# A change to a kernel

A Trainium2 kernel in raw Bass. Each change is traced through the code before it is run; then its result is given, and at the end why.

## The inputs

From the reference program:

~~~python
kernel_name = 'mk_prb_d4_jaxref_r8_6b454a'
~~~

The reference program's inputs, by name, type and shape:

~~~text
L0_attn_query: float32 [16, 256, 128]
L0_attn_Wq: float32 [128, 128]
L0_attn_bq: float32 [128]
L0_attn_Wk: float32 [128, 128]
L0_attn_bk: float32 [128]
L0_attn_Wv: float32 [128, 128]
L0_attn_bv: float32 [128]
L0_attn_Wo: float32 [128, 128]
L0_attn_bo: float32 [128]
L0_ffn_w12: float32 [8, 512, 128]
L0_ffn_w3: float32 [8, 128, 256]
L0_ffn_gate_w: float32 [8, 128]
L1_attn_u: float32 [128]
L1_attn_w: float32 [128]
L1_attn_tmk: float32 [128]
L1_attn_tmv: float32 [128]
L1_attn_tmr: float32 [128]
L1_attn_Wk: float32 [128, 128]
L1_attn_Wv: float32 [128, 128]
L1_attn_Wr: float32 [128, 128]
L1_attn_Wo: float32 [128, 128]
L1_attn_bo: float32 [128]
L1_ffn_gate_W: float32 [128, 8]
L1_ffn_gate_b: float32 [8]
L1_ffn_expert_W: float32 [8, 128, 128]
L1_ffn_expert_b: float32 [8, 128]
L2_attn_Wq: float32 [1024, 128]
L2_attn_Wk: float32 [1024, 128]
L2_attn_Wv: float32 [1024, 128]
L2_attn_Wa: float32 [1024, 128]
L2_attn_ba: float32 [1024]
L2_attn_Wb: float32 [16, 128]
L2_attn_bb: float32 [16]
L2_attn_Wg: float32 [16, 128]
L2_attn_bg: float32 [16]
L2_attn_WaR: float32 [1024, 128]
L2_attn_baR: float32 [1024]
L2_attn_Wo: float32 [128, 1024]
L2_attn_ln_w: float32 [128]
L2_attn_ln_b: float32 [128]
L2_ffn_n1_w: float32 [128]
L2_ffn_n2_w: float32 [128]
L2_ffn_wq: float32 [128, 128]
L2_ffn_wk: float32 [128, 128]
L2_ffn_wv: float32 [128, 128]
L2_ffn_wo: float32 [128, 128]
L2_ffn_qn_w: float32 [8]
L2_ffn_kn_w: float32 [8]
L2_ffn_gate_w: float32 [4, 128]
L2_ffn_e0_up: float32 [256, 128]
L2_ffn_e0_down: float32 [128, 256]
L2_ffn_e1_w1: float32 [256, 128]
L2_ffn_e1_w2: float32 [256, 128]
L2_ffn_e1_down: float32 [128, 256]
L2_ffn_e2_l1: float32 [256, 128]
L2_ffn_e2_l2: float32 [256, 256]
L2_ffn_e2_l3: float32 [256, 256]
L2_ffn_e2_l4: float32 [128, 256]
L2_ffn_e3_down: float32 [128, 128]
L2_ffn_e3_up: float32 [256, 128]
L2_ffn_e3_out: float32 [128, 256]
L3_attn_Wq: float32 [128, 1024]
L3_attn_Wk: float32 [128, 1024]
L3_attn_Wv: float32 [128, 1024]
L3_attn_Wf: float32 [128, 1024]
L3_attn_Wb: float32 [128, 16]
L3_attn_A_log: float32 [16]
L3_attn_dt_bias: float32 [1024]
L3_attn_Wg: float32 [128, 1024]
L3_attn_bg: float32 [1024]
L3_attn_Wo: float32 [1024, 128]
L3_attn_norm_w: float32 [64]
L3_ffn_Wqkv: float32 [6, 128, 3072]
L3_ffn_q_scale: float32 [6, 64]
L3_ffn_k_scale: float32 [6, 64]
L3_ffn_Wo: float32 [6, 1024, 128]
L3_ffn_ln_g: float32 [6, 128]
L3_ffn_ln_b: float32 [6, 128]
L3_ffn_W1: float32 [6, 128, 682]
L3_ffn_b1: float32 [6, 682]
L3_ffn_W2: float32 [6, 341, 128]
L3_ffn_b2: float32 [6, 128]
~~~

## The kernel

This version passes the check below. Parts that the changes do not touch are left out, as marked.

~~~python
from contextlib import ExitStack
import concourse.bass as bass
from concourse import mybir
import numpy as np
F32 = mybir.dt.float32
U32 = mybir.dt.uint32
ALU = mybir.AluOpType
ACT = mybir.ActivationFunctionType
AX = mybir.AxisListType.X
P = 128
B, T, D = 16, 256, 128
N = B * T
BLK = 512
# ... lines 14 to 17 left out
HD = 64
INNER = HEADS * HD
PAIRS = HEADS // 2
# ... lines 21 to 34 left out
    def sb(self, name, shape, dt=F32):
        return self.ctx.enter_context(self.nc.sbuf_tensor(f"{self.name}_{name}", shape, dt))
# ... lines 37 to 42 left out
class Chain:
    def __init__(self, eng, sem, per_turn=0, turn=0):
        self.eng, self.sem, self.per_turn, self.turn, self.n = eng, sem, per_turn, turn, 0
    def link(self, ins):
        ins.then_inc(self.sem, 1)
# ... lines 48 to 55 left out
class Pack:
    def __init__(self):
        self.at, self.n, self.rows = {}, 0, {}
    def add(self, name, rows, cols):
        self.at[name] = (self.n, rows, cols)
        self.n += cols
    def of(self, tile, name):
        a, rows, cols = self.at[name]
# ... lines 64 to 66 left out
    for name, rows, cols in pieces:
# ... lines 68 to 137 left out
def linear_attention(nc, g, w):
    W = lambda n: L0.of(w, n)
    with Stage(nc, "l0a") as st:
# ... lines 141 to 151 left out
        exp_ready, phi_ready, s_ready, masked = (st.sem(n) for n in ("exp_ready", "phi_ready", "s_ready", "masked"))
        numden_ready, ctx_ready, o_ready, added, dve_step = (
            st.sem(n) for n in ("numden_ready", "ctx_ready", "o_ready", "added", "dve_step"))
        with nc.Block() as blk:
            @blk.tensor
            def _(pe):
                with pe.Fori(0, B) as b:
# ... lines 159 to 167 left out
                    mm.then_inc(s_ready, 1)
# ... lines 169 to 174 left out
            def _(act):
                with act.Fori(0, B) as b:
                    act.wait_ge(added, b + 1)
                    nc.scalar.activation(xb[:], g.xn[:, bass.ds(b * T, T)], ACT.Copy).then_inc(xb_ready, 1)
# ... lines 179 to 183 left out
                    nc.scalar.activation(neg[:], neg[:], ACT.Exp).then_inc(exp_ready, 1)
            @blk.vector
            def _(dve):
                nc.vector.memset(kv[:, :, 2 * D:2 * D + 1], 1.0).then_inc(ones_set, 1)
                nc.vector.sem_inc(added, 1)
                dve.wait_ge(ones_set, 1)
                with dve.Fori(0, B) as b:
# ... lines 191 to 197 left out
                    dve.wait_ge(s_ready, b + 1)
# ... lines 199 to 208 left out
                    nc.vector.sem_inc(added, 1)
# ... lines 210 to 213 left out
    before = g.c("before%d" % E).rearrange("p (a e) -> p a e", a=1).to_broadcast([P, TILES, E * E])
# ... lines 215 to 222 left out
def gate(nc, g, name, act_t, wgate, bias_row, E, weigh, prob_t):
    with Stage(nc, name) as st:
# ... lines 225 to 228 left out
        rank, one = st.sb("rank", [P, TILES, E]), st.sb("one", [P, TILES, 1])
# ... lines 230 to 232 left out
        with nc.Block() as blk:
# ... lines 234 to 249 left out
            def _(act):
                act.wait_ge(exp_in, 1)
                nc.scalar.activation(s[:], s[:], ACT.Exp).then_inc(exp_out, 1)
            @blk.vector
            def _(dve):
# ... lines 255 to 259 left out
                for half in range(2):
                    dve.wait_ge(turned, half + 1)
# ... lines 262 to 338 left out
def wkv_attention(nc, g, w):
    W = lambda n: L1.of(w, n)
    with Stage(nc, "l1a") as st:
# ... lines 342 to 350 left out
        with nc.Block() as blk:
# ... lines 352 to 363 left out
            def _(act):
                with act.Fori(0, B) as i:
# ... lines 366 to 369 left out
                    nc.scalar.activation(e2[:], e2x[:], ACT.Exp).then_inc(exps_ready, 1)
            @blk.vector
            def _(dve):
# ... lines 373 to 376 left out
                with dve.Fori(0, B) as i:
# ... lines 378 to 381 left out
                    for n, t in enumerate(("tmk", "tmv", "tmr")):
                        ins = nc.vector.scalar_tensor_tensor(out=mix[:, n, :], in0=g.xn[:, bass.ds(i * T, T)], scalar=W(t),
                                                             in1=mix[:, n, :], op0=ALU.mult, op1=ALU.add)
                    ins.then_inc(mixed, 1)
# ... lines 386 to 422 left out
def linear_experts(nc, g, w, prob_t):
    EW = L1.of(w, "ew").rearrange("p (e n) -> p e n", e=8)
    with Stage(nc, "l1f") as st:
        pr_ps, o_ps = st.ps("pr_ps", [P, 2, BLK]), st.ps("o_ps", [P, BLK])
        xc = st.sb("xc", [P, 2, BLK])
        comb_ready, scaled, used, out_used, dve_step = (
            st.sem(n) for n in ("comb_ready", "scaled", "used", "out_used", "dve_step"))
        with nc.Block() as blk:
            @blk.tensor
            def _(pe):
                nc.tensor.sem_inc(used, 2)
                with pe.Fori(0, NBLK) as i:
                    pb = prob_t[:, block(i)]
                    def spread(e):
                        pe.wait_ge(scaled, i * 8 + e + 1)
# ... lines 438 to 442 left out
                    for e in range(8):
                        if e < 7:
                            spread(e + 1)
                        pe.wait_ge(scaled, i * 8 + e + 3)
                        nc.tensor.matmul(o_ps[:], EW[:, e, :], xc[:, e % 2, :], start=False, stop=(e == 7)).then_inc(used, 1)
            @blk.vector
            def _(dve):
                nc.vector.sem_inc(scaled, 2)
                nc.vector.sem_inc(out_used, 1)
                with dve.Fori(0, NBLK) as i:
                    c = Chain(dve, dve_step, 1, i)
                    for e in range(8):
                        dve.wait_ge(comb_ready, i * 8 + e + 1)
                        dve.wait_ge(used, i * 8 + e + 1)
                        nc.vector.tensor_tensor(xc[:, e % 2, :], g.xn[:, block(i)], pr_ps[:, e % 2, :],
                                                ALU.mult).then_inc(scaled, 1)
# ... lines 459 to 469 left out
def delta_attention(nc, g, dram):
    kept = nc.dram_tensor("xn_kept", (P, N), F32).ap()
    I32 = mybir.dt.int32
    with Stage(nc, "l2d") as st:
# ... lines 474 to 488 left out
        at = lambda n: arena[:, n * INNER:(n + 1) * INNER]
# ... lines 490 to 493 left out
        O = at(8)
# ... lines 495 to 498 left out
        A, AR = st.sb("A", [P, HEADS, 2, P]), st.sb("AR", [P, HEADS, P])
# ... lines 500 to 505 left out
        big = st.ps("big", [P, 8, BLK])
# ... lines 507 to 516 left out
        S = {n: st.sem(n) for n in names}
        split = lambda ap: ap.rearrange("p (f q d) -> p q f d", q=2, d=HD)
        even_odd = lambda a: big[:, a:a + 2, :].rearrange("p q (f d) -> p q f d", d=HD)
        time = lambda tile_, gi, ci: tile_.rearrange("p (b t) -> p b t", t=T)[:, bass.ds(gi * GB, GB), bass.ds(ci * CH, CH)]
        def tensor_tile(pe, t):
# ... lines 522 to 548 left out
            pe.wait_ge(S["ln_ready"], 2 * t + 1)
# ... lines 550 to 558 left out
            pe.wait_ge(S["ln_ready"], 2 * t + 2)
# ... lines 560 to 567 left out
            for p_ in range(PAIRS // 2):
# ... lines 569 to 571 left out
                for wv in range(2):
                    f = 2 * p_ + wv
                    for par in range(2):
                        rows = slice(par * HD, (par + 1) * HD)
# ... lines 576 to 601 left out
            def by_batch(bank0, h, src, m, state, stop):
                f, par = divmod(h, 2)
                rows = slice(par * HD, (par + 1) * HD)
# ... lines 605 to 618 left out
            pe.wait_ge(S["scaled"], t + 1)
# ... lines 620 to 644 left out
            def update(k_, u_, out):
                for h in range(HEADS):
                    f, par = divmod(h, 2)
                    for b in range(GB):
                        rows, cols = slice(32 * b, 32 * b + 32), slice(h * HD, (h + 1) * HD)
# ... lines 650 to 660 left out
            pe.wait_ge(S["ot_ready"], t + 1)
            for f in range(PAIRS):
                mm = nc.tensor.matmul(big[:, 6, 0:P], W("wo")[:, f * D:(f + 1) * D], OT[:, f, :], start=(f == 0), stop=(f == PAIRS - 1))
            mm.then_inc(S["y_ready"], 1)
        def scalar_tile(act, t, gi, ci):
            act.wait_ge(S["added"], t + 1)
            nc.scalar.activation(xt[:].rearrange("p (b t) -> p b t", t=CH), time(g.xn[:], gi, ci), ACT.Copy).then_inc(S["xt_ready"], 1)
            for u, dst in enumerate((kn, q, v[:])):
                act.wait_ge(S["proj_ready"], 7 * t + u + 1)
                nc.scalar.activation(dst, wide(2 * (u % 2)), ACT.Copy).then_inc(S["act_used"], 1)
                if u == 0:
                    act.wait_ge(S["act_used"], 3 * t + 1)
                    nc.scalar.activation(ep, kn, ACT.Square).then_inc(S["squared"], 1)
                    act.wait_ge(S["summed"], t + 1)
# ... lines 675 to 677 left out
            def decays(s):
                act.wait_ge(S["dve_used"], 4 * t + 2 * s + 1)
                nc.scalar.activation(ez, ez, ACT.Exp).then_inc(S["exp_done"], 1)
                act.wait_ge(S["exp_done"], 2 * t + s + 1)
                nc.scalar.activation(sp_, ez, ACT.Ln, bias=1.0).then_inc(S["ln_ready"], 1)
                act.wait_ge(S["dve_used"], 4 * t + 2 * s + 2)
                nc.scalar.activation(em, ep, ACT.Exp, scale=-1.0)
                nc.scalar.activation(ep, ep, ACT.Exp).then_inc(S["e_ready"], 1)
                act.wait_ge(S["ends_ready"], 2 * t + s + 1)
                nc.scalar.activation(er[:, s].rearrange("p f b k -> p (f b k)"), big[:, 7, 64 * s:64 * s + 64], ACT.Exp,
                                     scale=-1.0).then_inc(S["ends_used"], 1)
            def flips(n0, dsts):
                for n, dst in enumerate(dsts):
                    act.wait_ge(S["flipped"], 7 * t + n0 + n + 1)
                    nc.scalar.activation(dst, big[:, 4:6, :].rearrange("p c (f n) -> p (c f) n", n=P), ACT.Copy).then_inc(S["flip_used"], 1)
# ... lines 693 to 696 left out
            for p_ in range(PAIRS // 2):
                for l in range(4):
                    for wv in range(2):
# ... lines 700 to 706 left out
                        nc.scalar.activation(dst, src, ACT.Copy).then_inc(S["nl_moved"], 1)
            act.wait_ge(S["s2"], t + 1)
            nc.scalar.activation(U, wide(2), ACT.Copy).then_inc(S["u_ready"], 1)
            act.wait_ge(S["s5"], t + 1)
            nc.scalar.activation(UR, wide(2), ACT.Copy).then_inc(S["ur_ready"], 1)
            act.wait_ge(S["s6"], t + 1)
            for par in range(2):
                ins = nc.scalar.activation(split(O)[:, par], even_odd(4)[:, par], ACT.Copy)
            ins.then_inc(S["o_ready"], 1)
            act.wait_ge(S["o_flipped"], t + 1)
            nc.scalar.activation(OT, big[:, 6:8, :].rearrange("p c (f n) -> p (c f) n", n=P), ACT.Copy).then_inc(S["ot_ready"], 1)
# ... lines 718 to 725 left out
        def vector_tile(dve, t, gi, ci):
            c = Chain(dve, S["dve_step"], LINKS, t)
            dve.wait_ge(S["squared"], t + 1)
            nc.vector.tensor_reduce(ss[:], heads(ep), AX, ALU.add).then_inc(S["summed"], 1)
# ... lines 730 to 752 left out
            for s, state in enumerate((SS, RR)):
# ... lines 754 to 757 left out
                ins = nc.vector.tensor_tensor(flat, flat, fac[:, s].rearrange("p b f -> p (b f)").unsqueeze(2).to_broadcast([P, 32, HD]), ALU.mult)
            ins.then_inc(S["scaled"], 1)
            nc.vector.tensor_tensor(heads(X), heads(v[:]), by_head(bgm[:, 0, :]), ALU.mult)
            for p_ in range(PAIRS // 2):
                for wv in range(2):
# ... lines 763 to 765 left out
                    for par in range(2):
# ... lines 767 to 772 left out
                        ins = nc.vector.copy_predicated(AR[:, h, :], keep_r[:, 1, :], b[:, 1, :])
                    ins.then_inc(S["masked"], 1)
# ... lines 775 to 794 left out
            dve.wait_ge(S["y_ready"], t + 1)
            xs = time(g.x[:], gi, ci)
            c.link(nc.vector.tensor_tensor(xs, xs, big[:, 6, 0:P].rearrange("p (b t) -> p b t", t=CH), ALU.add))
            nc.vector.sem_inc(S["added"], 1)
            c.close()
        LINKS = 4 + 2 + 4 + 3 + 1
        with nc.Block() as blk:
# ... lines 802 to 819 left out
            def _(dve):
                for buf in (A, AR, NL):
                    ins = nc.vector.memset(buf[:], 0.0)
                nc.vector.sem_inc(S["added"], 1)
                ins.then_inc(S["zeroed"], 1)
# ... lines 825 to 841 left out
def rms_norm(nc, name, src, dst, mean_w, eps_col, weight):
    with Stage(nc, name) as st:
        sq, root = st.sb("sq", [P, 2, BLK]), st.sb("root", [P, 2, BLK])
        ms_ps = st.ps("ms", [P, 2, BLK])
        squared, ms_ready, root_ready, normed, step = (st.sem(n) for n in ("squared", "ms_ready", "root_ready", "normed", "step"))
        with nc.Block() as blk:
            @blk.tensor
            def _(pe):
                with pe.Fori(0, NBLK // 2) as i:
                    for k in range(2):
                        pe.wait_ge(squared, 2 * i + k + 1)
                        pe.wait_ge(root_ready, 2 * i + k + 1)
                        nc.tensor.matmul(ms_ps[:, k, :], mean_w, sq[:, k, :], start=True, stop=True).then_inc(ms_ready, 1)
            @blk.scalar
            def _(act):
                nc.scalar.sem_inc(root_ready, 2)
                with act.Fori(0, NBLK // 2) as i:
                    for k in range(2):
                        nc.scalar.activation(sq[:, k, :], src[:, block(2 * i + k)], ACT.Square).then_inc(squared, 1)
                    for k in range(2):
                        act.wait_ge(ms_ready, 2 * i + k + 1)
                        act.wait_ge(normed, 2 * i + k + 1)
                        nc.scalar.activation(root[:, k, :], ms_ps[:, k, :], ACT.Sqrt, bias=eps_col).then_inc(root_ready, 1)
            @blk.vector
            def _(dve):
                nc.vector.sem_inc(normed, 2)
                with dve.Fori(0, NBLK // 2) as i:
                    c = Chain(dve, step, 2, i)
                    for k in range(2):
                        dve.wait_ge(root_ready, 2 * i + k + 3)
# ... lines 872 to 875 left out
def causal_attention(nc, g, w, h):
    W = lambda n: L2F.of(w, n)
    with Stage(nc, "l2h") as st:
# ... lines 879 to 889 left out
        big = st.ps("big", [P, 8, BLK])
# ... lines 891 to 893 left out
        S = {n: st.sem(n) for n in names}
        with nc.Block() as blk:
            @blk.tensor
            def _(pe):
                pe.wait_ge(S["setup"], 1)
                with pe.Fori(0, B) as b:
# ... lines 900 to 902 left out
                    mm.then_inc(S["v_ready"], 1)
                    for j in range(QUADS):
# ... lines 905 to 910 left out
                        if j >= 2:
                            pe.wait_ge(S["root_ready"], QUADS * b + j - 1)
                        nc.tensor.matmul(big[:, 2 + j % 2, :], g.c("mean32"), sq[:, j % 2, :], start=True, stop=True).then_inc(S["ms_ready"], 1)
                    pe.wait_ge(S["normed"], QUADS * b + QUADS)
                    pe.wait_ge(S["v_moved"], b + 1)
                    def scores(n):
                        j, r = divmod(n, 4)
                        rows = slice(32 * r, 32 * r + 32)
# ... lines 919 to 923 left out
                        nc.tensor.matmul(big[:, r, 2 * P:3 * P], qk[rows, j, 0, P:T], qk[rows, j, 1, P:T], start=True, stop=False, tile_position=(32 * r, 0))
                        nc.tensor.matmul(big[:, r, 2 * P:3 * P], identb[:], maskb[:], start=False, stop=True).then_inc(S["s_ready"], 1)
# ... lines 926 to 955 left out
                    mm.then_inc(S["y_ready"], 1)
            @blk.scalar
            def _(act):
                with act.Fori(0, B) as b:
                    act.wait_ge(S["added"], b + 1)
                    nc.scalar.activation(hb[:], h[:, bass.ds(b * T, T)], ACT.Copy).then_inc(S["hb_ready"], 1)
                    act.wait_ge(S["v_ready"], b + 1)
                    nc.scalar.activation(v[:, :, :, 0:8], big[:, 7, 0:2 * P].rearrange("p (t h d) -> p t h d", t=2, d=8),
                                         ACT.Copy).then_inc(S["v_moved"], 1)
                    for j in range(QUADS):
# ... lines 966 to 968 left out
                        nc.scalar.activation(raw[:, j % 2, :], big[:, j % 2, :], ACT.Copy).then_inc(S["moved"], 1)
# ... lines 970 to 972 left out
                        nc.scalar.activation(root[:, j % 2, :], big[:, 2 + j % 2, :], ACT.Sqrt, bias=g.c("eps_rms")).then_inc(S["root_ready"], 1)
                    for n in range(HEADS):
# ... lines 975 to 977 left out
                        nc.scalar.activation(e[:, n % 4, 0:P], big[:, n % 4, 0:P], ACT.Exp, bias=mx[:, n % 4, 0:1], scale=8 ** -0.5)
                        nc.scalar.activation(e[:, n % 4, P:3 * P], big[:, n % 4, P:3 * P], ACT.Exp, bias=mx[:, n % 4, 1:2],
                                             scale=8 ** -0.5).then_inc(S["exp_ready"], 1)
# ... lines 981 to 983 left out
                        nc.scalar.activation(et[:, n % 2, :], big[:, 4 + n % 2, 0:3 * P], ACT.Copy).then_inc(S["et_ready"], 1)
            @blk.vector
            def _(dve):
                nc.vector.sem_inc(S["added"], 1)
# ... lines 988 to 991 left out
                with dve.Fori(0, B) as b:
                    c = Chain(dve, S["dve_step"], QUADS + 2 * HEADS + QUADS + 1, b)
                    for j in range(QUADS):
                        dve.wait_ge(S["root_ready"], QUADS * b + j + 1)
                        c.link(nc.vector.reciprocal(root[:, j % 2, :], root[:, j % 2, :]))
                        for n, wn in enumerate(("qn", "kn")):
                            cols = slice(n * T, (n + 1) * T)
                            ins = nc.vector.scalar_tensor_tensor(out=qk[:, j, n, :], in0=raw[:, j % 2, cols], scalar=W(wn),
                                                                 in1=root[:, j % 2, cols], op0=ALU.mult, op1=ALU.mult)
                        ins.then_inc(S["normed"], 1)
# ... lines 1002 to 1007 left out
                    for n in range(HEADS):
                        r = n % 4
                        dve.wait_ge(S["s_ready"], HEADS * b + n + 1)
# ... lines 1011 to 1019 left out
                    dve.wait_ge(S["y_ready"], b + 1)
                    for r in range(32, P, 32):
                        xs = g.xn[r:r + 32, bass.ds(b * T, T)]
                        ins = nc.vector.tensor_tensor(xs, xs, big[r:r + 32, 7, 0:T], ALU.add)
                    c.link(ins)
                    nc.vector.sem_inc(S["added"], 1)
# ... lines 1026 to 1044 left out
def mixed_experts(nc, g, w, xf, prob_t):
# ... lines 1046 to 1056 left out
    at = {c[0]: n for n, c in enumerate(CHUNKS)}
# ... lines 1058 to 1060 left out
    with Stage(nc, "l2m") as st:
        hid = st.sb("hid", [P, NC, BLK])
        big = st.ps("big", [P, 8, BLK])
        up_ready, hid_ready, scaled, used, spread, out_used, step = (
            st.sem(n) for n in ("up_ready", "hid_ready", "scaled", "used", "spread", "out_used", "step"))
        with nc.Block() as blk:
            @blk.tensor
            def _(pe):
                with pe.Fori(0, NBLK) as i:
                    def up(n):
# ... lines 1071 to 1074 left out
                        if name == "b1":
                            pe.wait_ge(scaled, NO * i + 3)
# ... lines 1077 to 1083 left out
                        if n in OUTS and OUTS.index(n) % 2 == 0:
                            e = OUTS.index(n) // 2
                            if e >= 2:
                                pe.wait_ge(scaled, NO * i + 2 * (e - 1))
                            nc.tensor.matmul(big[:, 6 + e % 2, :], g.c("pick8").rearrange("k (e m) -> k e m", e=8)[:, expert, :],
                                             prob_t[:, block(i)], start=True, stop=True).then_inc(spread, 1)
                    def down(m):
# ... lines 1091 to 1093 left out
                        pe.wait_ge(scaled, NO * i + m + 1)
# ... lines 1095 to 1114 left out
            def _(dve):
                nc.vector.sem_inc(out_used, 1)
                with dve.Fori(0, NBLK) as i:
                    c = Chain(dve, step, 2 + 1 + 1, i)
                    xs = g.x[:, block(i)]
                    for m, n in enumerate(OUTS):
# ... lines 1121 to 1124 left out
                        nc.vector.tensor_tensor(hid[:, n, :], hid[:, n, :], big[:, 6 + m // 2 % 2, :], ALU.mult).then_inc(scaled, 1)
                    c.link(nc.vector.tensor_tensor(xs, xs, g.xn[:, block(i)], ALU.add))
                    dve.wait_ge(used, NO * i + NO)
                    for r in range(32, P, 32):
                        xr = g.x[r:r + 32, block(i)]
                        ins = nc.vector.tensor_tensor(xr, xr, big[r:r + 32, 5, :], ALU.add)
                    c.link(ins)
# ... lines 1132 to 1134 left out
WINDOW = 32
# ... lines 1136 to 1139 left out
L3W = layout([("wq", P, INNER), ("wqr", P, INNER), ("wk", P, INNER), ("wkr", P, INNER), ("wv", P, INNER),
              ("wo", P, PAIRS * D), ("qs", P, 2), ("ks", P, 2)])
L3F = layout([("w1", P, 6 * P), ("b1", P, 6), ("w2", P, 3 * D), ("b2", P, 1), ("g", P, 1), ("b", P, 1)])
def decay_attention(nc, g, w):
    W = lambda n: L3A.of(w, n)
    with Stage(nc, "l3a") as st:
# ... lines 1146 to 1158 left out
        big = st.ps("big", [P, 8, BLK])
        nrm_ps = big[:, 4, 0:64].rearrange("p (t q h) -> p t q h", t=2, q=2)
        beta_ps = big[:, 5, 0:2 * HEADS].rearrange("p (t h) -> p t h", t=2)
        names = ("mask_arg", "mask_exp", "mask_done", "xb_ready", "proj_ready", "silu_ready", "sq_ready", "sq_used",
                 "nb_ready", "tok_ready", "tok_moved", "sqrt_ready", "scaled", "s_ready", "s_masked", "s_used",
                 "o_gated", "o_squared", "rms_arg", "rms_root", "o_normed", "turned", "ot_ready", "y_ready", "added",
                 "dve_step")
        S = {n: st.sem(n) for n in names}
# ... lines 1167 to 1173 left out
        def sums(pe, b, t, h):
            pe.wait_ge(S["s_masked"], 32 * b + t * HEADS + h + 3)
            for j in range(t + 1):
                mm = nc.tensor.matmul(big[:, 6 + h // 8, (h % 8) * HD:(h % 8 + 1) * HD], sc[:, h % 2, j * P:(j + 1) * P],
                                      v[:, j, h * HD:(h + 1) * HD], start=(j == 0), stop=(j == t))
            mm.then_inc(S["s_used"], 1)
        with nc.Block() as blk:
            @blk.tensor
            def _(pe):
                nc.tensor.sem_inc(S["s_used"], 2)
                nc.tensor.sem_inc(S["turned"], 1)
                with pe.Fori(0, B) as b:
# ... lines 1186 to 1198 left out
                    for t in range(2):
                        for n, (wn, sign, bias) in enumerate((("wv", None, None), ("wf", g.c("minus_row"), "dt"), ("wg", g.c("ones_row"), "bg"))):
                            u = t * 3 + n
                            pe.wait_ge(S["tok_moved"], b * 6 + u + 1)
                            for c in range(2):
                                cols = slice(c * BLK, (c + 1) * BLK)
# ... lines 1205 to 1209 left out
                    pe.wait_ge(S["scaled"], b + 1)
                    for t in range(2):
# ... lines 1212 to 1215 left out
                        for h in range(HEADS):
                            n = t * HEADS + h
                            r, f = (h % 2) * HD, h // 2
                            rows = slice(r, r + HD)
                            pe.wait_ge(S["s_masked"], 32 * b + n + 1)
                            for j in range(t + 1):
                                mm = nc.tensor.matmul(big[:, h % 2, j * P:(j + 1) * P], qk[rows, 1, f, j * P:(j + 1) * P],
                                                      qk[rows, 0, f, t * P:(t + 1) * P], start=True, stop=True)
                            mm.then_inc(S["s_ready"], 1)
# ... lines 1225 to 1231 left out
                        pe.wait_ge(S["ot_ready"], 2 * b + t + 1)
# ... lines 1233 to 1235 left out
                    mm.then_inc(S["y_ready"], 1)
            @blk.scalar
            def _(act):
                nc.scalar.activation(ealog[:], W("a_log"), ACT.Exp).then_inc(S["mask_arg"], 1)
                for h in range(HEADS):
                    act.wait_ge(S["mask_exp"], h + 1)
                    nc.scalar.activation(dmask[:, h, :], dmask[:, h, :], ACT.Exp).then_inc(S["mask_done"], 1)
                nc.scalar.sem_inc(S["tok_moved"], 1)
                nc.scalar.sem_inc(S["silu_ready"], 2)
                with act.Fori(0, B) as b:
                    act.wait_ge(S["added"], b + 1)
                    nc.scalar.activation(xb[:], g.xn[:, bass.ds(b * T, T)], ACT.Copy).then_inc(S["xb_ready"], 1)
# ... lines 1248 to 1261 left out
                    for t in range(2):
# ... lines 1263 to 1265 left out
                        nc.scalar.activation(ms[:], ms[:], ACT.Sqrt, bias=g.c("eps5"), scale=1.0 / HD).then_inc(S["rms_root"], 1)
                        act.wait_ge(S["turned"], 2 * b + t + 2)
                        nc.scalar.activation(ot[:, :, t * P:(t + 1) * P], big[:, 2:4, :].rearrange("p c (f n) -> p (c f) n", f=4),
                                             ACT.Copy).then_inc(S["ot_ready"], 1)
            @blk.vector
            def _(dve):
                nc.vector.sem_inc(S["added"], 1)
# ... lines 1273 to 1278 left out
                for h in range(HEADS):
                    dve.wait_ge(S["mask_done"], h + 1)
                    ins = nc.vector.tensor_tensor(dmask[:, h, :], dmask[:, h, :], g.c("earlier"), ALU.mult)
                setup = Chain(dve, st.sem("setup_done"))
                setup.link(ins)
                with dve.Fori(0, B) as b:
# ... lines 1285 to 1292 left out
                    nc.vector.tensor_tensor(vv, vv, kb[:].rearrange("p t h -> p (t h)").unsqueeze(2).to_broadcast([P, 32, HD]),
                                            ALU.mult).then_inc(S["scaled"], 1)
                    for t in range(2):
                        ins = nc.vector.tensor_tensor(gt[:, t, :].rearrange("p (h d) -> p h d", h=HEADS),
                                                      gt[:, t, :].rearrange("p (h d) -> p h d", h=HEADS),
                                                      nrm[:, t, 0, :].unsqueeze(2).to_broadcast([P, HEADS, HD]), ALU.mult)
                    c.link(ins)
                    for t in range(2):
                        for h in range(HEADS):
                            n = t * HEADS + h
                            dve.wait_ge(S["s_ready"], 32 * b + n + 1)
# ... lines 1304 to 1317 left out
                        c.link(nc.vector.tensor_tensor(o3, o3, ms[:].unsqueeze(2).to_broadcast([P, HEADS, HD]), ALU.mult))
                        nc.vector.tensor_tensor(o[:], o[:], gate_s[:, t, :], ALU.mult).then_inc(S["o_normed"], 1)
                    dve.wait_ge(S["y_ready"], b + 1)
                    xs = g.x[:, bass.ds(b * T, T)]
                    c.link(nc.vector.tensor_tensor(xs, xs, big[:, 2, 0:T], ALU.add))
                    nc.vector.sem_inc(S["added"], 1)
                    c.close()
def shift_copy(eng, dst, y, sem):
    d3, y3 = dst.rearrange("p (b t) -> p b t", t=T), y.rearrange("p (b t) -> p b t", t=T)
    eng.tensor_copy(d3[0:HD], y3[0:HD])
    eng.tensor_copy(d3[HD:P, :, 1:T], y3[HD:P, :, 0:T - 1])
    eng.memset(d3[HD:P, :, 0:1], 0.0).then_inc(sem, 1)
QT = (0, 96, 160)
KT = (0, 64, 128)
QN = 96
def wait_for(eng, sem, count):
    if not isinstance(count, int) or count > 0:
        eng.wait_ge(sem, count)
def window_attention(nc, g, w, layer):
    W = lambda n: L3W.of(w, n)
    y = g.xn
# ... lines 1339 to 1351 stand in the diff
        pr, pt = st.sb("pr", [P, 2, HG, P]), st.sb("pt", [P, 2, HG, QN])
        ot = st.sb("ot", [P, PAIRS, T])
        identb, maskb = st.sb("identb", [P, QN], mybir.dt.bfloat16), st.sb("maskb", [P, 2, HG, P], mybir.dt.bfloat16)
# ... lines 1355 to 1361 stand in the diff
                wait_for(pe, S["xb_ready"], b + 1)
                wait_for(pe, S["v_moved"], 6 * b)
            wait_for(pe, S["sq_ready"], PAIRS * b + f)
            for n, (wa, wb) in enumerate((("wq", "wqr"), ("wk", "wkr"))):
                nc.tensor.matmul(big[:, n, 0:T], W(wa)[:, f * P:(f + 1) * P], xb[:, par, :], start=True, stop=True)
                mm = nc.tensor.matmul(big[:, n, T:2 * T], W(wb)[:, f * P:(f + 1) * P], xb[:, par, :], start=True, stop=True)
            mm.then_inc(S["qk_ready"], 1)
        def pe_norm(pe, b, f):
            wait_for(pe, S["sq_ready"], PAIRS * b + f + 1)
            wait_for(pe, S["clamped"], PAIRS * b + f)
            nc.tensor.matmul(big[:, 2, :], g.c("head64"), sq[:, f % 2].rearrange("p n t -> p (n t)"),
                             start=True, stop=True).then_inc(S["norm_ready"], 1)
        def pe_v(pe, b, par, n):
            t, c = divmod(n, 2)
            if n < 2:
                wait_for(pe, S["sq_ready"], PAIRS * b + PAIRS)
            else:
                wait_for(pe, S["v_moved"], 6 * b + n - 1)
            nc.tensor.matmul(big[:, c, :], xb[:, par, KT[t]:KT[t] + P], W("wv")[:, c * BLK:(c + 1) * BLK],
                             start=True, stop=True).then_inc(S["v_ready"], 1)
        def pe_scores(pe, a, par, u):
            t, grp = divmod(u, PER_TILE)
            if u == 0:
                wait_for(pe, S["scaled"], PAIRS * a + PAIRS)
            wait_for(pe, S["exp_done"], GROUPS * a + u - 1)
            bank = big[0:QN, 3 + u % 2, :]
            nc.tensor.matmul(bank, identb[:], maskb[:, min(t, 1)].rearrange("p i n -> p (i n)"), start=True, stop=False)
            for i in range(HG // 2):
                f = grp * HG // 2 + i
                mm = nc.tensor.matmul(bank[:, 2 * i * P:2 * (i + 1) * P], qf[:, par, f, QT[t]:QT[t] + QN],
                                      kz[:, par, f, :, KT[t]:KT[t] + P], start=False, stop=i == HG // 2 - 1)
            mm.then_inc(S["s_ready"], 1)
        def pe_turn(pe, a, u):
            wait_for(pe, S["p_ready"], GROUPS * a + u + 1)
            wait_for(pe, S["pt_ready"], GROUPS * a + u)
# ... lines 1397 to 1399 left out
        def pe_mix(pe, a, par, u):
            t, grp = divmod(u, PER_TILE)
            j = grp // 2
            if u == 0:
                wait_for(pe, S["v_moved"], 6 * a + 6)
            if grp % 2 == 0:
                wait_for(pe, S["ot_ready"], 6 * a + 2 * t + j - 1)
                if t == 0 and j == 1:
                    wait_for(pe, S["added"], a)
            wait_for(pe, S["pt_ready"], GROUPS * a + u + 1)
            for i in range(HG):
                h = grp * HG + i
                f, odd = divmod(h, 2)
                mm = nc.tensor.matmul(big[odd * HD:(odd + 1) * HD, 6 + j, (f % 4) * QN:(f % 4 + 1) * QN],
                                      v[:, par, t, h * HD:(h + 1) * HD], pt[:, u % 2, i, :], start=True, stop=True)
            mm.then_inc(S["pt_used"], 1)
        def pe_out(pe, a):
            wait_for(pe, S["ot_ready"], 6 * a + 6)
            for f in range(PAIRS):
                mm = nc.tensor.matmul(big[:, 7, 0:T], W("wo")[:, f * D:(f + 1) * D], ot[:, f, :],
                                      start=(f == 0), stop=(f == PAIRS - 1))
            mm.then_inc(S["y_ready"], 1)
        def pe_project(pe, b, par, s):
            if s < PAIRS:
# ... lines 1424 to 1432 stand in the diff
                if u + 1 < GROUPS:
                    pe_scores(pe, a, par, u + 1)
                if not last:
                    pe_project(pe, a + 1, 1 - par, u)
                if u == 1 and not first:
# ... lines 1438 to 1441 left out
            pe_mix(pe, a, par, GROUPS - 1)
        def act_input(act, b, par):
            nc.scalar.activation(xb[0:HD, par, :], y[0:HD, bass.ds(b * T, T)], ACT.Copy)
            nc.scalar.activation(xb[HD:P, par, 1:T], y[HD:P, bass.ds(b * T, T - 1)], ACT.Copy).then_inc(S["xb_ready"], 1)
        def act_square(act, b, f):
# ... lines 1447 to 1463 stand in the diff
            for i in range(HG):
                ins = nc.scalar.activation(pr[0:QN, u % 2, i, :], big[0:QN, 3 + u % 2, i * P:(i + 1) * P], ACT.Exp,
                                           bias=nb[0:QN, u % 2, i:i + 1], accum_out=sm[0:QN, u % 2, i:i + 1])
            ins.then_inc(S["exp_done"], 1)
        def act_turned(act, a, u):
            wait_for(act, S["p_turned"], GROUPS * a + u + 1)
            wait_for(act, S["pt_used"], GROUPS * a + u - 1)
            nc.scalar.activation(pt[:, u % 2], big[:, 5, 0:HG * QN].rearrange("p (i n) -> p i n", n=QN),
                                 ACT.Copy).then_inc(S["pt_ready"], 1)
        def act_sums(act, a, m):
            t, j = divmod(m, 2)
            skip = QT[1] + QN - QT[2] if t == 2 else 0
            wait_for(act, S["pt_used"], GROUPS * a + PER_TILE * t + 2 * j + 2)
            if m == 0:
                wait_for(act, S["y_ready"], a)
            nc.scalar.activation(ot[:, 4 * j:4 * j + 4, QT[t] + skip:QT[t] + QN],
                                 big[:, 6 + j, 0:4 * QN].rearrange("p (f n) -> p f n", f=4)[:, :, skip:QN],
                                 ACT.Copy).then_inc(S["ot_ready"], 1)
# ... lines 1482 to 1493 stand in the diff
                    act_input(act, a + 1, 1 - par)
                act_exp(act, a, u)
                if not last:
                    act_project_1(act, a + 1, 1 - par, u)
# ... lines 1498 to 1501 left out
                    act_sums(act, a, u // 2 - 1)
            act_sums(act, a, 5)
        def dve_rotate(dve, b, f):
            wait_for(dve, S["qk_ready"], PAIRS * b + f + 1)
# ... lines 1506 to 1527 stand in the diff
            wait_for(dve, S["exp_done"], GROUPS * a + u - 1)
            nc.vector.tensor_reduce(nb[0:QN, u % 2, :], big[0:QN, 3 + u % 2, :].rearrange("p (i n) -> p i n", n=P), AX, ALU.max,
                                    negate=True).then_inc(S["max_ready"], 1)
        def dve_probs(dve, a, u):
            wait_for(dve, S["exp_done"], GROUPS * a + u + 1)
            nc.vector.reciprocal(rs[0:QN, u % 2, :], sm[0:QN, u % 2, :]).then_inc(S["inv_ready"], 1)
            wait_for(dve, S["inv_ready"], GROUPS * a + u + 1)
            nc.vector.tensor_tensor(pr[0:QN, u % 2], pr[0:QN, u % 2], rs[0:QN, u % 2, :].unsqueeze(2).to_broadcast([QN, HG, P]),
                                    ALU.mult).then_inc(S["p_ready"], 1)
        def dve_add(dve, a):
            wait_for(dve, S["y_ready"], a + 1)
            ys = y[:, bass.ds(a * T, T)]
            nc.vector.tensor_tensor(ys, ys, big[:, 7, 0:T], ALU.add).then_inc(S["added"], 1)
        def dve_project(dve, b, par, s):
            if s < PAIRS:
# ... lines 1543 to 1550 stand in the diff
                if u + 1 < GROUPS:
                    dve_max(dve, a, u + 1)
                dve_probs(dve, a, u)
                if not last:
                    dve_project(dve, a + 1, 1 - par, u)
                if u == 1 and not first:
                    dve_add(dve, a - 1)
# ... lines 1558 to 1573 stand in the diff
                    pe_turn_of(pe, 2 * i + 1, 1)
                    pe_turn_of(pe, 2 * i + 2, 0)
                pe_turn_of(pe, B - 1, 1, last=True)
                pe_out(pe, B - 1)
# ... lines 1578 to 1584 stand in the diff
                with act.Fori(0, (B - 2) // 2) as i:
                    act_turn_of(act, 2 * i + 1, 1)
                    act_turn_of(act, 2 * i + 2, 0)
                act_turn_of(act, B - 1, 1, last=True)
            @blk.gpsimd
# ... lines 1590 to 1596 left out
            def _(dve):
                nc.vector.memset(xb[HD:P, :, 0:1], 0.0)
                nc.vector.memset(kz[0:HD, :, :, 1, :], 0.0)
                nc.vector.memset(kz[HD:P, :, :, 0, :], 0.0)
                nc.vector.memset(pr[QN:P], 0.0)
                for n, s in enumerate(("qs", "ks")):
                    for m in range(2):
                        nc.vector.tensor_scalar(tab[:, n, m, :], g.c(("rot_q", "rot_k")[n])[:, m * T:(m + 1) * T], W(s)[:, m:m + 1], None, ALU.mult)
                nc.vector.tensor_copy(identb[:], g.c("ident")[:, 0:QN])
                for m in range(HG):
# ... lines 1607 to 1613 stand in the diff
                    dve_turn_of(dve, 2 * i + 1, 1)
                    dve_turn_of(dve, 2 * i + 2, 0)
                dve_turn_of(dve, B - 1, 1, last=True)
                dve_add(dve, B - 1)
def gated_mlp(nc, g, w, layer):
# ... lines 1619 to 1621 left out
    with Stage(nc, "l3f") as st:
# ... lines 1623 to 1629 left out
        h_ps, o_ps = st.ps("h_ps", [P, 3, 2, BLK]), st.ps("o_ps", [P, BLK])
        ge, hid = st.sb("ge", [P, 3, BLK]), st.sb("hid", [P, 3, BLK])
# ... lines 1632 to 1687 left out
def constants():
# ... lines 1689 to 1696 left out
    half = np.arange(0, HD, 2, dtype=np.float32)
    t = np.arange(T, dtype=np.float32)
    freqs = t[:, None] * (np.float32(1) / np.float32(10000) ** (half / np.float32(HD)))[None]
    base = (half + np.float32(0.4 * HD)) / np.float32(1.4 * HD)
    scale = base[None] ** ((t - T // 2) / np.float32(WINDOW // 2))[:, None]
# ... lines 1702 to 1706 left out
    made = {
# ... lines 1708 to 1711 left out
        "minus_row": np.full((1, P), -1.0), "pair": (i[:, None] // HD == np.arange(2)[None]),
        "head64": (i[:, None] // HD == i[None] // HD), "lag": np.where(lag >= 0, -lag, 0), "earlier": lag >= 0,
        "rot_q": rotation(8 * scale), "rot_k": rotation(np.float32(1) / scale),
# ... lines 1715 to 1722 left out
def program(nc, dram, out):
    ctx = ExitStack()
    with ctx:
        g = Shared()
        g.x = ctx.enter_context(nc.sbuf_tensor("x", [P, N], F32))
        g.xn = ctx.enter_context(nc.sbuf_tensor("xn", [P, N], F32))
# ... lines 1729 to 1800 left out
def fill(pack, pieces):
    a = np.zeros((P, pack.n), np.float32)
    for name, (at, rows, cols) in pack.at.items():
        piece = np.asarray(pieces[name], np.float32)
        assert piece.shape == (rows, cols), (name, piece.shape, rows, cols)
        a[:rows, at:at + cols] = piece
# ... lines 1807 to 1813 left out
def host_layout(i):
# ... lines 1815 to 1833 left out
    same = b_[:, None] == b_[None]
    row_t, col_t = t_[:, None], t_[None]
    upto, before = same & (row_t <= col_t), same & (row_t < col_t)
    after = same & (row_t > col_t)
# ... lines 1838 to 1871 left out
    swap = np.arange(INNER).reshape(HEADS, 2, HD // 2)[:, ::-1].reshape(-1)
    deep_w, deep_f = [], []
    for l in range(DEPTH):
        wq, wk, wv = np.split(i[a + "Wqkv"][l], 3, -1)
        qs, ks = (np.tile(i[a + s][l], 2) for s in ("q_scale", "k_scale"))
        deep_w.append(fill(L3W, {
            "wq": wq, "wqr": wq[:, swap], "wk": wk, "wkr": wk[:, swap], "wv": wv, "wo": by_pair(i[a + "Wo"][l]),
            "qs": np.stack([qs, qs[swap[:P]]], 1), "ks": np.stack([ks, ks[swap[:P]]], 1)}))
# ... lines 1880 to 1900 left out
~~~

## The check

Each version is built for the chip and then run in the instruction-level simulator with its race detector on. The run must end, and the outputs must be finite and agree with the reference within bounds. A version can fail by a data race, a semaphore race, a deadlock, NaN or inf, wrong values, a read of memory that it has not written, or a refusal by the build. The simulator fills memory that was never written with NaN and refuses most reads of bytes that still belong to an earlier tile. The race detector takes semaphore waits and drains, with what follows from them, as order. Queue order serves between TensorE's matmuls and transposes, except in the row-tile case below; on another engine it does not order a compute instruction's write after an earlier compute instruction's read, whatever the distance. It also counts as data races, when nothing orders them, two engines on one PSUM bank and 32-partition quadrant, reads included; two matmuls from different row tiles of one tiling mode into one bank and quadrant; and two Pool instructions in which different Q7 cores both read or both write the same 16 partitions, the cores being counted from each operand's start partition. A wait on an engine's compute instruction covers its earlier compute instructions. Most reads of SBUF or PSUM bytes last written under another tensor's name are refused, padding included.

## Change 1, to the kernel above

~~~diff
--- before.py
+++ after.py
@@ -1339,13 +1339,15 @@
     HG = 4
     GROUPS = 3 * HEADS // HG
     PER_TILE = HEADS // HG
+    LOGS = (5, 9)
+    ROOTS = {5: (0,), 6: (1,), 7: (2,), 8: (3,), 9: (4,), 10: (5, 6), 11: (7,)}
+    SCALES = {6: (0,), 7: (1,), 8: (2,), 9: (3,), 10: (4,), 11: (5, 6, 7)}
     with Stage(nc, "l3w") as st:
         tab = st.sb("tab", [P, 2, 2, T])
         xb = st.sb("xb", [P, 2, T])
         rot = st.sb("rot", [P, 2, 2, 2, T])
         sq = st.sb("sq", [P, 2, 2, T])
-        rn = st.sb("rn", [P, 2, 2, T])
-        ks = st.sb("ks", [P, 2, T])
+        rn = st.sb("rn", [P, PAIRS, 2, T])
         qf, kz = st.sb("qf", [P, 2, PAIRS, T]), st.sb("kz", [P, 2, PAIRS, 2, T])
         v = st.sb("v", [P, 2, 3, INNER])
         nb, sm, rs = (st.sb(n, [P, 2, HG]) for n in ("nb", "sm", "rs"))
@@ -1355,7 +1357,8 @@
         big = st.ps("big", [P, 8, BLK])
         names = ("tab_ready", "xb_ready", "qk_ready", "rot_done", "sq_ready", "norm_ready", "clamped", "ln_ready", "root_ready",
                  "summed", "scaled", "v_ready", "v_moved", "s_ready", "max_ready", "exp_done", "inv_ready", "p_ready", "p_turned",
-                 "pt_ready", "pt_used", "ot_ready", "y_ready", "added")
+                 "pt_ready", "pt_used", "ot_ready", "y_ready", "added",
+                 "pool_step")
         S = {n: st.sem(n) for n in names}
         def pe_qk(pe, b, par, f):
             if f == 0:
@@ -1424,9 +1427,9 @@
                 pe_qk(pe, b, par, s)
             if 1 <= s <= PAIRS:
                 pe_norm(pe, b, s - 1)
-            if PAIRS <= s < PAIRS + 3:
-                pe_v(pe, b, par, 2 * (s - PAIRS))
-                pe_v(pe, b, par, 2 * (s - PAIRS) + 1)
+            if s == PAIRS + 1:
+                for n in range(6):
+                    pe_v(pe, b, par, n)
         def pe_turn_of(pe, a, par, first=False, last=False):
             pe_scores(pe, a, par, 0)
             for u in range(GROUPS):
@@ -1447,17 +1450,13 @@
             wait_for(act, S["rot_done"], PAIRS * b + f + 1)
             wait_for(act, S["norm_ready"], PAIRS * b + f - 1)
             nc.scalar.activation(sq[:, f % 2], big[:, 0:2, 0:T], ACT.Square).then_inc(S["sq_ready"], 1)
+        def act_logs(act, b, half):
+            wait_for(act, S["clamped"], PAIRS * b + 4 * half + 4)
+            logs = rn[:, 4 * half:4 * half + 4].rearrange("p f n t -> p (f n t)")
+            nc.scalar.activation(logs, logs, ACT.Ln, scale=65536.0).then_inc(S["ln_ready"], 1)
         def act_root(act, b, f):
-            wait_for(act, S["clamped"], PAIRS * b + f + 1)
-            nc.scalar.activation(rn[:, f % 2], rn[:, f % 2], ACT.Ln, scale=65536.0).then_inc(S["ln_ready"], 1)
-            wait_for(act, S["ln_ready"], PAIRS * b + f + 1)
-            nc.scalar.activation(rn[:, f % 2], rn[:, f % 2], ACT.Exp, scale=-0.5).then_inc(S["root_ready"], 1)
-        def act_v(act, b, par, n):
-            if n == 0:
-                wait_for(act, S["pt_used"], GROUPS * (b - 1))
-            wait_for(act, S["v_ready"], 6 * b + n + 1)
-            nc.scalar.activation(v[:, par, n // 2, (n % 2) * BLK:(n % 2 + 1) * BLK], big[:, n % 2, :],
-                                 ACT.Copy).then_inc(S["v_moved"], 1)
+            wait_for(act, S["ln_ready"], 2 * b + f // 4 + 1)
+            nc.scalar.activation(rn[:, f], rn[:, f], ACT.Exp, scale=-0.5).then_inc(S["root_ready"], 1)
         def act_exp(act, a, u):
             wait_for(act, S["max_ready"], GROUPS * a + u + 1)
             wait_for(act, S["p_turned"], GROUPS * a + u - 1)
@@ -1482,12 +1481,11 @@
         def act_project_1(act, b, par, s):
             if s < PAIRS:
                 act_square(act, b, s)
-            if PAIRS <= s < PAIRS + 3:
-                act_v(act, b, par, 2 * (s - PAIRS))
-                act_v(act, b, par, 2 * (s - PAIRS) + 1)
         def act_project_2(act, b, s):
-            if 1 <= s <= PAIRS:
-                act_root(act, b, s - 1)
+            if s in (LOGS[0], LOGS[1]):
+                act_logs(act, b, LOGS.index(s))
+            for f in ROOTS.get(s, ()):
+                act_root(act, b, f)
         def act_turn_of(act, a, par, last=False):
             for u in range(GROUPS):
                 if u == 0 and not last:
@@ -1506,22 +1504,25 @@
             wait_for(dve, S["summed"], PAIRS * b + f - 1)
             nc.vector.tensor_tensor(rot[:, f % 2].rearrange("p a b t -> p a (b t)"), big[:, 0:2, :],
                                     tab[:].rearrange("p a b t -> p a (b t)"), ALU.mult).then_inc(S["rot_done"], 1)
+        def dve_v(dve, b, par, n):
+            if n == 0:
+                wait_for(dve, S["pt_used"], GROUPS * (b - 1))
+            wait_for(dve, S["v_ready"], 6 * b + n + 1)
+            nc.vector.tensor_copy(v[:, par, n // 2, (n % 2) * BLK:(n % 2 + 1) * BLK], big[:, n % 2, :]).then_inc(S["v_moved"], 1)
         def dve_clamp(dve, b, f):
             wait_for(dve, S["norm_ready"], PAIRS * b + f + 1)
-            wait_for(dve, S["scaled"], PAIRS * b + f - 1)
-            nc.vector.tensor_scalar(rn[:, f % 2].rearrange("p n t -> p (n t)"), big[:, 2, :], 1e-24, None,
+            wait_for(dve, S["scaled"], PAIRS * (b - 1) + f + 1)
+            nc.vector.tensor_scalar(rn[:, f].rearrange("p n t -> p (n t)"), big[:, 2, :], 1e-24, None,
                                     ALU.max).then_inc(S["clamped"], 1)
         def dve_scale(dve, b, par, f):
             wait_for(dve, S["root_ready"], PAIRS * b + f + 1)
             wait_for(dve, S["summed"], PAIRS * b + f + 1)
-            if f == 0:
-                wait_for(dve, S["s_ready"], GROUPS * (b - 1))
-            nc.vector.scalar_tensor_tensor(out=qf[:, par, f, :], in0=qf[:, par, f, :], scalar=256.0, in1=rn[:, f % 2, 0, :],
+            nc.vector.scalar_tensor_tensor(out=qf[:, par, f, :], in0=qf[:, par, f, :], scalar=256.0, in1=rn[:, f, 0, :],
                                            op0=ALU.mult, op1=ALU.mult)
             for odd in range(2):
                 rows = slice(odd * HD, (odd + 1) * HD)
-                ins = nc.vector.scalar_tensor_tensor(out=kz[rows, par, f, odd, :], in0=ks[rows, f % 2, :], scalar=256.0,
-                                                     in1=rn[rows, f % 2, 1, :], op0=ALU.mult, op1=ALU.mult)
+                ins = nc.vector.scalar_tensor_tensor(out=kz[rows, par, f, odd, :], in0=kz[rows, par, f, odd, :], scalar=256.0,
+                                                     in1=rn[rows, f, 1, :], op0=ALU.mult, op1=ALU.mult)
             ins.then_inc(S["scaled"], 1)
         def dve_max(dve, a, u):
             wait_for(dve, S["s_ready"], GROUPS * a + u + 1)
@@ -1543,8 +1544,11 @@
                 dve_rotate(dve, b, s)
             if 1 <= s <= PAIRS:
                 dve_clamp(dve, b, s - 1)
-            if 2 <= s <= PAIRS + 1:
-                dve_scale(dve, b, par, s - 2)
+            if s == PAIRS + 1:
+                for n in range(6):
+                    dve_v(dve, b, par, n)
+            for f in SCALES.get(s, ()):
+                dve_scale(dve, b, par, f)
         def dve_turn_of(dve, a, par, first=False, last=False):
             dve_max(dve, a, 0)
             for u in range(GROUPS):
@@ -1558,16 +1562,22 @@
         def pool_sums(pool, b, par):
             for f in range(PAIRS):
                 wait_for(pool, S["rot_done"], PAIRS * b + f + 1)
-                wait_for(pool, S["scaled"], PAIRS * b + f - 1)
                 if f == 0:
                     wait_for(pool, S["s_ready"], GROUPS * (b - 1))
-                nc.gpsimd.tensor_tensor(qf[:, par, f, :], rot[:, f % 2, 0, 0, :], rot[:, f % 2, 0, 1, :], ALU.add)
-                nc.gpsimd.tensor_tensor(ks[:, f % 2, :], rot[:, f % 2, 1, 0, :], rot[:, f % 2, 1, 1, :], ALU.add).then_inc(S["summed"], 1)
+                nc.gpsimd.tensor_tensor(qf[:, par, f, :], rot[:, f % 2, 0, 0, :], rot[:, f % 2, 0, 1, :], ALU.add).then_inc(S["pool_step"], 1)
+                for odd in range(2):
+                    rows = slice(odd * HD, (odd + 1) * HD)
+                    wait_for(pool, S["pool_step"], 2 * (PAIRS * b + f) + 1 + odd)
+                    ins = nc.gpsimd.tensor_tensor(kz[rows, par, f, odd, :], rot[rows, f % 2, 1, 0, :], rot[rows, f % 2, 1, 1, :], ALU.add)
+                    if odd == 0:
+                        ins.then_inc(S["pool_step"], 1)
+                ins.then_inc(S["summed"], 1)
+                wait_for(pool, S["summed"], PAIRS * b + f + 1)
         with nc.Block() as blk:
             @blk.tensor
             def _(pe):
                 pe.wait_ge(S["tab_ready"], 1)
-                for s in range(PAIRS + 3):
+                for s in range(GROUPS):
                     pe_project(pe, 0, 0, s)
                 pe_turn_of(pe, 0, 0, first=True)
                 with pe.Fori(0, (B - 2) // 2) as i:
@@ -1578,7 +1588,7 @@
             @blk.scalar
             def _(act):
                 act_input(act, 0, 0)
-                for s in range(PAIRS + 3):
+                for s in range(GROUPS):
                     act_project_1(act, 0, 0, s)
                     act_project_2(act, 0, s)
                 act_turn_of(act, 0, 0)
@@ -1607,7 +1617,7 @@
                     ins = nc.vector.tensor_copy(maskb[:, :, m, :], g.c("window").rearrange("p (a n) -> p a n", a=2))
                 ins.then_inc(S["tab_ready"], 1)
                 dve.wait_ge(S["tab_ready"], 1)
-                for s in range(PAIRS + 2):
+                for s in range(GROUPS):
                     dve_project(dve, 0, 0, s)
                 dve_turn_of(dve, 0, 0, first=True)
                 with dve.Fori(0, (B - 2) // 2) as i:
~~~

### Trace

1. The hunks in order, without judgement.
   - Constants: LOGS, ROOTS and SCALES, three schedules over step s. `rn` grows to `[P, PAIRS, 2, T]`; `ks` goes.
   - Names: semaphore `pool_step` is added.
   - `pe_project`: all six `pe_v` move to s = 9 (PSUM banks 0 and 1).
   - ScalarE: `act_logs` (one Ln over four pairs, `ln_ready` twice per batch), `act_root` (Exp on `rn[:, f]`); `act_v` is removed, also from `act_project_1`; `act_project_2` follows the tables.
   - VectorE: `dve_v` raises `v_moved`; clamp and scale index `rn[:, f]`; scale works in place on `kz` and loses its `s_ready` wait; `dve_project` follows the tables.
   - Pool: sums go to `qf` and straight to `kz`, with `pool_step` waits; the `scaled` wait goes.
   - Prologues run s = 0..11 (GROUPS = 3*16/4 = 12, PAIRS = 8).

2. Space. `rn` goes from 4 KiB to 16 KiB per partition and `ks` gives back 2 KiB, so growth is 10 KiB. The printed tiles of this stage come to about 123 KiB: tab 4, xb 2, rot 8, sq 4, rn 16, qf 16, kz 32, v 24, pr 4, pt 3, ot 8, maskb 2. `x` and `xn` add 32. One layer's weights add about 24, giving about 180 KiB against roughly 208 usable. Constants and weight buffering are left out, so the total cannot be formed; nothing printed shows an overflow.

3. Table coverage. ROOTS names 0..7 once each, ascending (5:0, 6:1, 7:2, 8:3, 9:4, 10:5,6, 11:7). SCALES names 0..7 once each (6:0 … 10:4, 11:5,6,7). Both last keys are 11, so a turn of 12 steps reaches them and `range(GROUPS)` reaches them in the prologue. The older ranges of 10 and 11 would not have. Counts `root_ready` 8b+f+1 and `scaled` 8b+f+1 therefore match increment order.

4. Can `pe_v` overwrite banks 0 and 1 while they are read? n = 0 and 1 wait `sq_ready` 8b+8. The square of f = 7 waits `rot_done` 8b+8, so VectorE's rotate and ScalarE's square have both left the banks. n = 2..5 wait `v_moved` 6b+n-1: n = 2 needs one copy (bank 0), n = 5 needs four (bank 1 last read by n = 3). The next batch's `pe_qk` f = 0 waits `v_moved` 6b. `v_moved` has one incrementer now, VectorE. No bank overlap.

5. Does `dve_v` overwrite `v[:, par]` still in use? Batch b reuses the parity of b-2. `wait_for(dve, S["pt_used"], GROUPS * (b - 1))` counts every mix of batches 0..b-2. For b = 0 the count is -12 and for b = 1 it is 0; both are integers and skipped. `pe_mix` reads after `v_moved` 6a+6. An fp32 `tensor_copy` from PSUM to SBUF is legal on VectorE.

6. Waits removed with `act_v`: `v_ready` and `pt_used` on ScalarE. The dangerous dependent is `act_input`, which prints no wait and overwrites `xb[:, par]`. Batch a+1 overwrites the slot that `pe_v` of batch a-1 read in turn a-2. Is ScalarE still behind those reads? In turn a-1 it ran `act_exp`, which waits `max_ready`; `dve_max` waits `s_ready` of turn a-1, raised by a TensorE matmul issued after those `pe_v`. A wait on an engine's compute instruction covers its earlier compute instructions. First trip: batch 2 goes into slot 0 during turn 1, and turn 0's `act_exp` stands behind the prologue's `pe_v`. Batch 1 uses slot 1, unused before. The removed wait is thus replaced by `act_exp`'s chain.

7. `rn` hazards. Clamp writes `rn[:, f]` after `scaled` 8(b-1)+f+1, which is the same f one batch earlier; the scale that read it has finished, and that scale waited `root_ready`, so ScalarE's Exp is behind it too. Half 0 of the logs waits `clamped` 8b+4, half 1 waits 8b+8. Exp waits `ln_ready` 2b+f//4+1: f = 3 gives 2b+1, f = 4 gives 2b+2. Half 1's Ln touches slots 4..7 only, so scale reading slot 3 meantime is disjoint. All bytes of each half are written by the four clamps before Ln reads them.

8. Pool. For f at k = 8b+f: the `qf` op raises `pool_step` to 2k+1; odd = 0 waits 2k+1 and raises it to 2k+2; odd = 1 waits 2k+2 and raises `summed` to k+1; then Pool waits `summed` k+1. This matters because an operand starting at partition 64 is counted from core 0 while the full-width op gives that block to core 4. The Trainium skill's GPSIMD reference says consecutive Pool instructions are no barrier between cores. Every neighbouring pair here has a wait between, batch boundaries included. `odd` indices are correct: rows 0:64 go to index 0, rows 64:128 to index 1, the complement of the memset zeros.

9. Is the lost `s_ready` wait in `dve_scale` needed? `kz` and `qf` of parity par are read by batch b-2's scores. Pool waits `s_ready` 12(b-1) at f = 0 before its first write, and scale waits `summed` 8b+f+1, which follows. Pool's write against the older scale of b-2 is ordered, since those scores waited `scaled`. Memsets precede `rot_done` on VectorE, and `rot_done` gates Pool. `rot` reuse: rotate f waits `summed` 8b+f-1, so f-2 is fully summed, its `kz` parts included.

10. Deadlock, middle turn. At u = 9 TensorE does scores 10 (needs `exp_done` of u = 8), then the six `pe_v`. VectorE does max 10, probs 9 (needs `act_exp` 9, fed by VectorE's max at u = 8), then six copies that interleave with TensorE. Scale 3 then needs root 3, ScalarE step 8. At u = 5 logs need clamp 3, VectorE step 4. At u = 11 scale 7 needs ScalarE's step 11, which needs at most probs 11, issued before `dve_project`. Exact places of `act_turned`, `act_project_2`, `pe_turn` and the mix within a turn are left out; with them after the printed project lines no cycle arises. In the prologue, step 6's rotate needs `sq_ready` 6 at ScalarE step 5, whose logs need only VectorE step 4.

11. Legality and values. `scalar_tensor_tensor` on rows 64:128 has in0 and in1 both starting at 64, so one quadrant. The Ln view of four contiguous pairs, 2048 elements, is plain. Arithmetic is unchanged apart from the engine that moves v.

12. Weighing: no fault follows from the printed lines. The riskiest new accesses are the Pool writes into `kz`, closed by the `s_ready` wait at f = 0 and the `pool_step` and `summed` waits; the loss of `act_v`'s waits is closed by `act_exp`'s chain. What remains open is the unseen space total and the unseen turn lines. The forecast is a pass.

Verdict before the run: it passes the check (chance of passing: 85 in 100).

### Result

The version passed the check.

## Why change 1 passed

A near version failed with a data race:

~~~text
RaceCondition: Serialization hazard (Pool instruction with Q7 core 4 reading SBUF partitions 64-79 then Pool instruction with Q7 core 0 reading SBUF partitions 64-79): the earlier instruction is Pool instruction #165 and engine Pool is only synchronized with Pool instructions through #164 when the current instruction issues; two Q7 cores both reading, or both writing, the same 16 SBUF partitions at the same time can corrupt data and hang the Pool engine (seen on trn2 hardware). Make the Pool engine wait for the earlier instruction's completion before it issues the current one.
Earlier instruction:
[cut]
~~~

From that version to this one:

~~~diff
--- before.py
+++ after.py
@@ -1358,5 +1358,6 @@
         names = ("tab_ready", "xb_ready", "qk_ready", "rot_done", "sq_ready", "norm_ready", "clamped", "ln_ready", "root_ready",
                  "summed", "scaled", "v_ready", "v_moved", "s_ready", "max_ready", "exp_done", "inv_ready", "p_ready", "p_turned",
-                 "pt_ready", "pt_used", "ot_ready", "y_ready", "added")
+                 "pt_ready", "pt_used", "ot_ready", "y_ready", "added",
+                 "pool_step")
         S = {n: st.sem(n) for n in names}
         def pe_qk(pe, b, par, f):
@@ -1564,9 +1565,13 @@
                 if f == 0:
                     wait_for(pool, S["s_ready"], GROUPS * (b - 1))
-                nc.gpsimd.tensor_tensor(qf[:, par, f, :], rot[:, f % 2, 0, 0, :], rot[:, f % 2, 0, 1, :], ALU.add)
+                nc.gpsimd.tensor_tensor(qf[:, par, f, :], rot[:, f % 2, 0, 0, :], rot[:, f % 2, 0, 1, :], ALU.add).then_inc(S["pool_step"], 1)
                 for odd in range(2):
                     rows = slice(odd * HD, (odd + 1) * HD)
+                    wait_for(pool, S["pool_step"], 2 * (PAIRS * b + f) + 1 + odd)
                     ins = nc.gpsimd.tensor_tensor(kz[rows, par, f, odd, :], rot[rows, f % 2, 1, 0, :], rot[rows, f % 2, 1, 1, :], ALU.add)
+                    if odd == 0:
+                        ins.then_inc(S["pool_step"], 1)
                 ins.then_inc(S["summed"], 1)
+                wait_for(pool, S["summed"], PAIRS * b + f + 1)
         with nc.Block() as blk:
             @blk.tensor
~~~

The weakest place is Pool. The change lets it write `kz` directly, so an operand over `rows` 64 to 127 follows the full-width `qf` sum. By the check's rule, cores are counted from each operand's start partition: `qf` gives partitions 64-79 to core 4, the `odd` = 1 sum gives them to core 0.

The near version has no wait between them, and its message names exactly that: core 4 reading 64-79, then core 0, with Pool synchronized only through #164 and the earlier instruction #165. Of the printed Pool lines of this stage, only the `qf` sum gives 64-79 to core 4 and only the `odd` = 1 sum gives them to core 0, so the order in the message is that pair; the instructions themselves are cut.

Here `wait_for(pool, S["pool_step"], 2 * (PAIRS * b + f) + 1 + odd)` closes it. With k = 8b+f, `odd` = 1 waits for 2k+2, which the `odd` = 0 sum raises, and that covers the earlier `qf` sum. The reverse pair, `odd` = 1 followed by the next pair's `qf` sum, is closed by the trailing `wait_for(pool, S["summed"], PAIRS * b + f + 1)`; no run of a version lacking only that line is shown.

Reuse of `kz` and `qf` by batch b stands behind Pool's `s_ready` wait of 12(b-1), which covers scores through batch b-2.

On a chip. No chip run of this version is shown, and a pass in the simulator leaves that open.

The trace in hindsight. The forecast was right. Step 8 decided it: it found the core 0 and core 4 mappings of the block at partition 64 and the waits on both sides of the `odd` = 1 sum, which is the fault of the near version's message. Recounted: 2k+1 and 2k+2 on `pool_step`, 12 steps against last keys 11, 123 KiB of listed tiles, 10 KiB growth, and `v_moved` 6b+4 for n = 5 all hold. Step 2 left the space total open and step 10 rested on left-out turn lines; the result settles both, since the version built and its run ended. Step 6 rightly replaced the waits lost with `act_v` by the chain from `max_ready` to `s_ready`.

To carry over. When a change gives Pool an operand that starts at another partition than its neighbours, count the Q7 cores of each operand from its start, and look for a completion wait both before and after that instruction, across the loop's next trip too.
